# A change to a kernel

A Trainium2 kernel in raw Bass. Each change is traced through the code before it is run; then its result is given, and at the end why.

## The inputs

The reference program's inputs, by name, type and shape:

~~~text
x: float32 [8, 128, 128]
ctx_1024: float32 [8, 77, 128]
cond_1024: float32 [8, 128]
mask_BxS2_bf1: bool [8, 77]
mask_SxS_bk0: bool [128, 128]
L0_xcond_Wq: float32 [128, 128]
L0_xcond_bq: float32 [128]
L0_xcond_Wkv: float32 [128, 256]
L0_xcond_bkv: float32 [256]
L0_xcond_Wp: float32 [128, 128]
L0_xcond_bp: float32 [128]
L0_xcond_Wss_q: float32 [128, 256]
L0_xcond_bss_q: float32 [256]
L0_xcond_Wss_kv: float32 [128, 256]
L0_xcond_bss_kv: float32 [256]
L1_xcond_adaLN_W: float32 [128, 1152]
L1_xcond_adaLN_b: float32 [1152]
L1_xcond_norm1_w: float32 [128]
L1_xcond_qkv_W: float32 [128, 384]
L1_xcond_attn_out_W: float32 [128, 128]
L1_xcond_normc_w: float32 [128]
L1_xcond_cq_W: float32 [128, 128]
L1_xcond_ck_W: float32 [128, 128]
L1_xcond_cv_W: float32 [128, 128]
L1_xcond_co_W: float32 [128, 128]
L1_xcond_norm2_w: float32 [128]
L1_xcond_mlp_W1: float32 [128, 512]
L1_xcond_mlp_b1: float32 [512]
L1_xcond_mlp_W2: float32 [512, 128]
L1_xcond_mlp_b2: float32 [128]
L2_xcond_W_mod: float32 [128, 768]
L2_xcond_b_mod: float32 [768]
L2_xcond_W_qkv: float32 [128, 384]
L2_xcond_b_qkv: float32 [384]
L2_xcond_W_proj: float32 [128, 128]
L2_xcond_b_proj: float32 [128]
L2_xcond_W_qc: float32 [128, 128]
L2_xcond_b_qc: float32 [128]
L2_xcond_W_kvc: float32 [128, 256]
L2_xcond_b_kvc: float32 [256]
L2_xcond_W_cproj: float32 [128, 128]
L2_xcond_b_cproj: float32 [128]
L2_xcond_W_mlp1: float32 [128, 512]
L2_xcond_b_mlp1: float32 [512]
L2_xcond_W_mlp2: float32 [512, 128]
L2_xcond_b_mlp2: float32 [128]
L3_xcond_ln1_w: float32 [256, 128]
L3_xcond_ln1_b: float32 [256]
L3_xcond_ln2_w: float32 [256, 128]
L3_xcond_ln2_b: float32 [256]
L3_xcond_ln3_w: float32 [256, 128]
L3_xcond_ln3_b: float32 [256]
L3_xcond_qkv_w: float32 [384, 128]
L3_xcond_sa_out_w: float32 [128, 128]
L3_xcond_q_w: float32 [128, 128]
L3_xcond_k_w: float32 [128, 128]
L3_xcond_v_w: float32 [128, 128]
L3_xcond_ca_out_w: float32 [128, 128]
L3_xcond_ffn_w1: float32 [512, 128]
L3_xcond_ffn_b1: float32 [512]
L3_xcond_ffn_w2: float32 [128, 512]
L3_xcond_ffn_b2: float32 [128]
~~~

## The kernel

This version passes the check below.

~~~python
from contextlib import ExitStack
import numpy as np
import concourse.bass as bass
from concourse import mybir
F32 = mybir.dt.float32
BF16 = mybir.dt.bfloat16
ALU = mybir.AluOpType
ACT = mybir.ActivationFunctionType
AX_X = mybir.AxisListType.X
P = 128
B, T, D = 8, 128, 128
TC = 77
H, HD = 16, 8
NCH = 2
CB = B // NCH
CW = CB * T
XW = CB * TC
FF = 4
SCALE = float(HD) ** -0.5
BIG = float(2.0 ** 100)
EXP_LN_SET = "natural_log_exp_and_others"
ATTN = [(0, False), (1, True), (1, False), (2, True), (2, False), (3, True), (3, False)]
NA = len(ATTN)
NE = NA * NCH
QUADS = 4
PHASE_QUADS = CB * QUADS
MODS = ["L0q", "L0kv", "L1sa", "L1x", "L1m", "L2a", "L2m", "L3n1", "L3n2", "L3n3"]
GATES = ["L1sa", "L1x", "L1m", "L2a", "L2m"]
NM, NG = len(MODS), len(GATES)
NM0 = 2
ROWS = ([("scale", n) for n in MODS[:NM0]] + [("shift", n) for n in MODS[:NM0]] + [("scale", n) for n in MODS[NM0:]]
        + [("shift", n) for n in MODS[NM0:]] + [("gate", n) for n in GATES])
ROW = {r: i for i, r in enumerate(ROWS)}
NR, NR0 = len(ROWS), 2 * NM0
MOD_OF_SILU = ["L0q", "L0kv", "L2a", "L2m"]
BCOLS = ["zero", "L0bq", "L0bk", "L0bv", "L0bp", "L2bq", "L2bk", "L2bv", "L2bproj", "L2bqc", "L2bkc", "L2bvc", "L2bcp",
         "L1b2", "L2b2", "L3b2"] + [f"L{l}b1_{j}" for l in (1, 2, 3) for j in range(FF)]
BC = {n: i for i, n in enumerate(BCOLS)}
NBC = len(BCOLS)
WBLOCKS = {
    0: ["q", "k", "v", "o"],
    1: ["sq", "sqr", "sk", "skr", "sv", "so", "xq", "xk", "xv", "xo"] + [f"up{j}" for j in range(FF)] + [f"dn{j}" for j in range(FF)],
    2: ["sq", "sk", "sv", "so", "xq", "xk", "xv", "xo"] + [f"up{j}" for j in range(FF)] + [f"dn{j}" for j in range(FF)],
    3: ["sq", "sqr", "sk", "skr", "sv", "so", "xq", "xqr", "xk", "xkr", "xv", "xo"] + [f"up{j}" for j in range(FF)] + [f"dn{j}" for j in range(FF)],
}
WCOL = {}
for _l in WBLOCKS:
    for _n in WBLOCKS[_l]:
        WCOL[(_l, _n)] = 128 * len(WCOL)
NW = 128 * len(WCOL)
WSPAN = {l: (WCOL[(l, WBLOCKS[l][0])], WCOL[(l, WBLOCKS[l][-1])] + 128) for l in WBLOCKS}
CONSTS = {"center": 128, "mean": 128, "headmask": 4, "groupscale": 4, "ident": 128, "ones": 128,
          "cos": 128, "sin": 128, "cos2": 128, "sin2": 128}
CCOL, NC = {}, 0
for _n, _w in CONSTS.items():
    CCOL[_n] = (NC, NC + _w)
    NC += _w
NC0 = CCOL["ident"][0]
NS = B + NR + NM - NM0 + NBC
def dense_steps(f):
    a, c = divmod(f, NCH)
    steps = []
    def norm(src, mod, eps):
        steps.extend([dict(kind="center", src=src, c=c), dict(kind="var", src=src, mod=mod, eps=eps, c=c)])
    def proj(dst, layer, name, mode, src="xn", width=CW, **more):
        steps.append(dict(kind="proj", dst=dst, w=(layer, name), mode=mode, src=src, width=width, c=c, **more))
        if mode == "rope":
            steps.append(dict(kind="proj", dst=dst, w=(layer, name + "r"), mode="rope2", src=src, width=width, c=c, **more))
    def post(a_done):
        layer, own = ATTN[a_done]
        gate = {(1, True): "L1sa", (1, False): "L1x", (2, True): "L2a"}.get((layer, own))
        w = (layer, "o" if layer == 0 else "so" if own else "xo")
        steps.append(dict(kind="post", w=w, gate=gate, bias={0: 0, 3: 1, 4: 2}.get(a_done, "zero"), c=c))
    def mlp(layer, mod, gate):
        norm("x", mod, 1e-6 if layer == 2 else 1e-5)
        steps.extend(dict(kind="up", layer=layer, j=j, c=c) for j in range(FF))
        steps.append(dict(kind="gelu", layer=layer, c=c))
        steps.append(dict(kind="down", layer=layer, gate=gate, bias=f"L{layer}b2", c=c))
    def value(src, name, n):
        steps.append(dict(kind="v", w=(layer, name), src=src, n=n, c=c))
    layer, own = ATTN[a] if a < NA else (None, None)
    if layer == 0:
        norm("ctx", "L0kv", 1e-5)
        proj("k", 0, "k", "bias", bias="L0bk", width=XW)
        value("xn", "v", TC)
    elif layer is not None and not own:
        if layer == 1:
            proj("k", 1, "xk", "bias", src="ctx", bias="zero", width=XW)
        elif layer == 2:
            norm("ctx", None, 1e-6)
            proj("k", 2, "xk", "bias", bias="L2bkc", width=XW)
        else:
            proj("k", 3, "xk", "rope", src="ctx", tabs=("cos", "sin"), width=XW, period=TC)
        value("xn" if layer == 2 else "ctx", "xv", TC)
    if a > 0:
        post(a - 1)
    if a == 3:
        mlp(1, "L1m", "L1m")
    if a == 5:
        mlp(2, "L2m", "L2m")
    if a == NA:
        mlp(3, "L3n3", None)
        return steps
    norm("x", {0: "L0q", 1: "L1sa", 2: "L1x", 3: "L2a", 4: None, 5: "L3n1", 6: "L3n2"}[a], 1e-6 if layer == 2 else 1e-5)
    if not own:
        if layer == 0:
            proj("q", 0, "q", "bias", bias="L0bq")
        elif layer == 1:
            proj("q", 1, "xq", "any")
        elif layer == 2:
            proj("q", 2, "xq", "bias", bias="L2bqc")
        else:
            proj("q", 3, "xq", "rope", tabs=("cos", "sin"), period=T)
        return steps
    if layer == 2:
        proj("q", 2, "sq", "bias", bias="L2bq")
        proj("k", 2, "sk", "bias", bias="L2bk")
    else:
        tabs = ("cosq", "sinq", "cos2", "sin2") if layer == 1 else ("cos", "sin", "cos", "sin")
        proj("q", layer, "sq", "rope", tabs=tabs[0:2], period=T)
        proj("k", layer, "sk", "rope", tabs=tabs[2:4], period=T)
    value("xn", "sv", T)
    return steps
DIVIDE_SLOT = 1
FIRST_SLOT, LAST_SLOT = 0, 12
def pause(before, kind):
    if before is None:
        return 0.0
    if kind == "center":
        return W_X if before in ("post", "down") else 1.0
    if before == "var":
        return W_XN
    if kind == "var":
        return W_VAR
    return {"gelu": 0.0, "down": W_DOWN, "up": W_UP}.get(kind, 1.0)
W_X, W_XN, W_VAR, W_DOWN, W_UP = 2.0, 2.0, 1.0, 2.0, 1.0
def slots_of(steps):
    times, before, t = [], None, 0.0
    for s in steps:
        t += pause(before, s["kind"])
        times.append(t)
        before = s["kind"]
    room = LAST_SLOT + 0.999 - FIRST_SLOT
    slots = [int(FIRST_SLOT + at * room / max(t, 1.0)) for at in times]
    slots = [min(max(v, 0), LAST_SLOT) for v in slots]
    low = 0
    for i, s in enumerate(steps):
        low = max(low, slots[i], DIVIDE_SLOT + 1 if s["kind"] == "post" else 0)
        slots[i] = low
    return slots
def plan():
    count = dict(use=0, norm=0, rope=0, qraw=0, kraw=0, post=0, mlp=0, up=0)
    posts = [0] * NCH
    lists = []
    xn_reader = -1
    for f in range(NE + NCH):
        steps = dense_steps(f)
        slots = [[] for _ in range(PHASE_QUADS)]
        for s, at in zip(steps, slots_of(steps)):
            slots[at].append(s)
            s["phase"] = f
            kind = s["kind"]
            if kind != "gelu":
                s["use"] = count["use"]
                count["use"] += 1
            s["norm"] = count["norm"] - (kind == "var")
            s["xn_reader"] = xn_reader
            if kind == "center":
                count["norm"] += 1
                s["x_posts"] = count["post"]
            if kind == "up" or s.get("src") == "xn":
                xn_reader = s["use"]
            if s.get("mode") in ("rope", "rope2"):
                s["rope"] = count["rope"]
                count["rope"] += s["mode"] == "rope2"
            if kind == "proj" and s["mode"] in ("bias", "any"):
                s["raw"] = count[s["dst"] + "raw"]
                count[s["dst"] + "raw"] += 1
            if kind in ("post", "down"):
                s["post"] = count["post"]
                count["post"] += 1
                posts[s["c"]] = count["post"]
            s["mlp"] = count["mlp"]
            count["mlp"] += kind == "down"
        lists.append(slots)
    return lists, posts
def blocks_kernel(nc, xT, ctxT, small, wmod, weights, consts, mask, maskT, cmaskT, cmask, outT):
    lists, last_posts = plan()
    with ExitStack() as stack:
        def sb(name, shape, dt=F32):
            return stack.enter_context(nc.sbuf_tensor(name, shape, dt))
        def ps(name):
            return stack.enter_context(nc.psum_tensor(name, [P, 512], F32))
        def sem(name):
            return stack.enter_context(nc.semaphore(name))
        x = sb("x", [P, B * T])
        ctx = sb("ctx", [P, B * TC])
        smalls = sb("smalls", [P, NS])
        cond, bm = smalls[:, 0:B], smalls[:, B:B + NR]
        nwt, bc = smalls[:, B + NR:NS - NBC], smalls[:, NS - NBC:NS]
        wm = sb("wm", [P, NR * 128])
        w = sb("w", [P, NW])
        cst = sb("cst", [P, NC])
        m8 = sb("m8", [P, T], mybir.dt.uint8)
        mT8 = sb("mT8", [P, T], mybir.dt.uint8)
        cmT8 = sb("cmT8", [TC, B], mybir.dt.uint8)
        cm8 = sb("cm8", [P, B * TC], mybir.dt.uint8)
        silu = sb("silu", [P, B])
        mod = sb("mod", [P, NR, B])
        pcol = sb("pcol", [P, 3])
        epst = sb("epst", [P, 2])
        mf = sb("mf", [P, T])
        mTf = sb("mTf", [P, T])
        cmTf = sb("cmTf", [TC, B])
        cmf = sb("cmf", [P, B, TC])
        anyq = sb("anyq", [P, T])
        cosq = sb("cosq", [P, T])
        sinq = sb("sinq", [P, T])
        anyc = sb("anyc", [P, B])
        noanyc = sb("noanyc", [P, B])
        anyr = sb("anyr", [P, 1])
        noany = sb("noany", [P, 1])
        mb = sb("mb", [P, T], BF16)
        cb = sb("cb", [P, B, TC], BF16)
        identb = sb("identb", [P, 128], BF16)
        sq = sb("sq", [P, CW])
        lnv = sb("lnv", [P, CW])
        rstd = sb("rstd", [P, CW])
        xhat = sb("xhat", [P, CW])
        xn = sb("xn", [P, CW])
        ropea = sb("ropea", [P, CW])
        ropeb = sb("ropeb", [P, CW])
        qraw = sb("qraw", [P, CW])
        kraw = sb("kraw", [P, CW])
        delta = sb("delta", [P, CW])
        hid = sb("hid", [P, FF, CW])
        qz = [sb(f"qz{c}", [P, QUADS, CW]) for c in range(NCH)]
        kbd = [sb(f"kbd{c}", [P, 4, CW]) for c in range(NCH)]
        vpad = [sb(f"vpad{c}", [P, CB, 4, 4, 32]) for c in range(NCH)]
        oT = [sb(f"oT{c}", [P, CW]) for c in range(NCH)]
        rmax = sb("rmax", [P, 8, 4])
        weights_q = sb("weights_q", [P, 3, 512])
        sums = sb("sums", [P, 2, H])
        inverse = sb("inverse", [P, H])
        inverse8 = sb("inverse8", [P, 2, P])
        probs = sb("probs", [P, 2, QUADS, 512])
        inverseT = sb("inverseT", [P, 128])
        scores = [ps(f"scores{i}") for i in range(3)]
        turned = [ps(f"turned{i}") for i in range(2)]
        av = ps("av")
        dense = [ps(f"dense{i}") for i in range(2)]
        x_loaded = [sem(f"x_loaded{c}") for c in range(NCH)]
        ctx_loaded = sem("ctx_loaded")
        small_loaded = sem("small_loaded")
        masks_loaded = sem("masks_loaded")
        wm_loaded = [sem(f"wm_loaded{i}") for i in range(2)]
        consts_loaded = [sem(f"consts_loaded{i}") for i in range(2)]
        w_loaded = [sem(f"w_loaded{l}") for l in range(4)]
        stored = sem("stored")
        silu_ready = sem("silu_ready")
        masks_ready = sem("masks_ready")
        eps_ready = sem("eps_ready")
        mod0_summed = sem("mod0_summed")
        tables_summed = sem("tables_summed")
        setup_chain = sem("setup_chain")
        setup_done = sem("setup_done")
        vpad_zero = sem("vpad_zero")
        dense_full = [sem(f"dense_full{i}") for i in range(2)]
        dense_empty = [sem(f"dense_empty{i}") for i in range(2)]
        sq_ready = sem("sq_ready")
        lnv_ready = sem("lnv_ready")
        rstd_ready = sem("rstd_ready")
        xhat_ready = sem("xhat_ready")
        xn_ready = sem("xn_ready")
        rope_halves = sem("rope_halves")
        rope_summed = sem("rope_summed")
        qraw_ready = sem("qraw_ready")
        kraw_ready = sem("kraw_ready")
        q_ready = sem("q_ready")
        k_ready = sem("k_ready")
        v_ready = sem("v_ready")
        x_ready = sem("x_ready")
        hidden_raw = sem("hidden_raw")
        hidden_ready = sem("hidden_ready")
        scores_ready = sem("scores_ready")
        max_ready = sem("max_ready")
        exp_ready = sem("exp_ready")
        turned_ready = sem("turned_ready")
        probs_ready = sem("probs_ready")
        av_ready = sem("av_ready")
        inverse_ready = sem("inverse_ready")
        inverse8_ready = sem("inverse8_ready")
        inverseT_ready = sem("inverseT_ready")
        out_ready = sem("out_ready")
        def wcol(key):
            return w[:, WCOL[key]:WCOL[key] + 128]
        def const(name):
            return cst[:, CCOL[name][0]:CCOL[name][1]]
        def tab(name):
            return {"cosq": cosq, "sinq": sinq}[name][:, :] if name in ("cosq", "sinq") else const(name)
        def chunk(name, c):
            if name == "x":
                return x[:, c * CW:(c + 1) * CW]
            if name == "ctx":
                return ctx[:, c * XW:(c + 1) * XW]
            return None
        def width_of(s):
            return XW if s["src"] == "ctx" else CW
        def wait_dense_full(eng, use):
            eng.wait_ge(dense_full[use % 2], use // 2 + 1)
        def post_bias(s):
            return pcol[:, s["bias"]:s["bias"] + 1] if isinstance(s["bias"], int) else bc[:, BC[s["bias"]]:BC[s["bias"]] + 1]
        def nk_of(n):
            return T if ATTN[n // PHASE_QUADS // NCH][1] else TC
        NQ = NE * PHASE_QUADS
        NU = NQ // QUADS
        block = stack.enter_context(nc.Block())
        @block.sync
        def _(sp):
            def weights_of(l):
                lo, hi = WSPAN[l]
                sp.dma_start(w[:, lo:hi], weights[:, lo:hi]).then_inc(w_loaded[l], 16)
            sp.dma_start(smalls[:, :], small).then_inc(small_loaded, 16)
            sp.dma_start(cst[:, 0:NC0], consts[:, 0:NC0]).then_inc(consts_loaded[0], 16)
            sp.dma_start(x[:, 0:CW], xT[:, 0:CW]).then_inc(x_loaded[0], 16)
            sp.dma_start(wm[:, 0:NR0 * 128], wmod[:, 0:NR0 * 128]).then_inc(wm_loaded[0], 16)
            weights_of(0)
            sp.dma_start(ctx[:, :], ctxT).then_inc(ctx_loaded, 16)
            sp.dma_start(cst[:, NC0:NC], consts[:, NC0:NC]).then_inc(consts_loaded[1], 16)
            sp.dma_start(x[:, CW:2 * CW], xT[:, CW:2 * CW]).then_inc(x_loaded[1], 16)
            sp.dma_start(m8[:, :], mask).then_inc(masks_loaded, 16)
            sp.dma_start(mT8[:, :], maskT).then_inc(masks_loaded, 16)
            sp.dma_start(cmT8[:, :], cmaskT).then_inc(masks_loaded, 16)
            sp.dma_start(cm8[:, :], cmask.to_broadcast([P, B * TC])).then_inc(masks_loaded, 16)
            sp.dma_start(wm[:, NR0 * 128:NR * 128], wmod[:, NR0 * 128:NR * 128]).then_inc(wm_loaded[1], 16)
            for l in (2, 1, 3):
                weights_of(l)
            for c in range(NCH):
                sp.wait_ge(x_ready, last_posts[c])
                sp.dma_start(outT[:, c * CW:(c + 1) * CW], x[:, c * CW:(c + 1) * CW]).then_inc(stored, 16)
            sp.wait_ge(stored, 16 * NCH)
        @block.tensor
        def _(pe):
            def modulations(rows):
                for t in rows:
                    src = silu[:, :] if ROWS[t][1] in MOD_OF_SILU else cond
                    mm = pe.matmul(av[:, B * t:B * t + B], wm[:, 128 * t:128 * t + 128], src, start=True, stop=True)
                return mm
            def setup_layer0():
                pe.wait_ge(small_loaded, 16)
                pe.wait_ge(silu_ready, 1)
                pe.wait_ge(wm_loaded[0], 16)
                modulations(range(NR0)).then_inc(mod0_summed, 1)
            def setup_rest():
                pe.wait_ge(wm_loaded[1], 16)
                modulations(range(NR0, NR))
                pe.wait_ge(w_loaded[2], 16)
                for t, (key, bias) in enumerate([((0, "o"), "L0bv"), ((2, "so"), "L2bv"), ((2, "xo"), "L2bvc")]):
                    pe.matmul(av[:, B * NR + t:B * NR + t + 1], wcol(key), bc[:, BC[bias]:BC[bias] + 1], start=True, stop=True)
                pe.wait_ge(masks_ready, 2)
                pe.matmul(av[:, 256:256 + T], const("ones"), mTf[:, :], start=True, stop=True)
                pe.matmul(av[:, 256 + T:256 + T + B], const("ones")[0:TC, :], cmTf[:, :], start=True, stop=True).then_inc(tables_summed, 1)
            def step(s):
                kind = s["kind"]
                if kind == "gelu":
                    return
                use, c = s["use"], s["c"]
                bank = dense[use % 2]
                if use >= 2:
                    pe.wait_ge(dense_empty[use % 2], use // 2)
                if kind == "center":
                    if s["src"] == "x":
                        pe.wait_ge(consts_loaded[0], 16)
                        pe.wait_ge(x_loaded[c], 16)
                        if s["x_posts"]:
                            pe.wait_ge(x_ready, s["x_posts"])
                    else:
                        pe.wait_ge(ctx_loaded, 16)
                    mm = pe.matmul(bank[:, 0:width_of(s)], const("center"), chunk(s["src"], c), start=True, stop=True)
                elif kind == "var":
                    pe.wait_ge(sq_ready, s["norm"] + 1)
                    mm = pe.matmul(bank[:, 0:width_of(s)], const("mean"), sq[:, 0:width_of(s)], start=True, stop=True)
                elif kind == "proj":
                    pe.wait_ge(w_loaded[s["w"][0]], 16)
                    if s["src"] == "xn":
                        pe.wait_ge(xn_ready, s["norm"])
                    src = chunk("ctx", c) if s["src"] == "ctx" else xn[:, 0:s["width"]]
                    mm = pe.matmul(bank[:, 0:s["width"]], wcol(s["w"]), src, start=True, stop=True)
                elif kind == "v":
                    if s["src"] == "xn":
                        pe.wait_ge(xn_ready, s["norm"])
                    n = s["n"]
                    src = chunk("ctx", c) if s["src"] == "ctx" else xn[:, 0:CB * n]
                    for b in range(CB):
                        mm = pe.matmul(bank[0:n, 128 * b:128 * b + 128], src[:, n * b:n * b + n], wcol(s["w"]), start=True, stop=True)
                elif kind == "post":
                    pe.wait_ge(out_ready, CB * (s["phase"] - NCH + 1))
                    mm = pe.matmul(bank[:, :], wcol(s["w"]), oT[c][:, :], start=True, stop=True)
                elif kind == "up":
                    pe.wait_ge(xn_ready, s["norm"])
                    mm = pe.matmul(bank[:, :], wcol((s["layer"], f"up{s['j']}")), xn[:, :], start=True, stop=True)
                elif kind == "down":
                    pe.wait_ge(hidden_ready, s["mlp"] + 1)
                    for j in range(FF):
                        mm = pe.matmul(bank[:, :], wcol((s["layer"], f"dn{j}")), hid[:, j, :], start=(j == 0), stop=(j == FF - 1))
                mm.then_inc(dense_full[use % 2], 1)
            def score(n):
                e, g, b = n // PHASE_QUADS, n % QUADS, n // QUADS % CB
                c, nk = e % NCH, nk_of(n)
                layer, own = ATTN[e // NCH]
                if g == 0:
                    pe.wait_ge(q_ready, n // QUADS + 1)
                    pe.wait_ge(k_ready, n // QUADS + 1)
                if n >= 3:
                    pe.wait_ge(exp_ready, n - 2)
                out = scores[n % 3][:, 0:4 * nk].rearrange("p (h k) -> p h k", h=4)
                masked = layer == 1
                mm = pe.matmul(out, qz[c][:, g, T * b:T * b + T], kbd[c][:, :, nk * b:nk * b + nk], start=True, stop=not masked)
                if masked and own:
                    mm = pe.matmul(out, identb[:, :], mb[:, None, :].to_broadcast([P, 4, T]), start=False, stop=True)
                elif masked:
                    bb = c * CB + b
                    mm = pe.matmul(out, identb[:, :], cb[:, bb:bb + 1, :].to_broadcast([P, 4, TC]), start=False, stop=True)
                mm.then_inc(scores_ready, 1)
            def turn(n):
                nk = nk_of(n)
                pe.wait_ge(exp_ready, n + 1)
                if n >= 2:
                    pe.wait_ge(probs_ready, n - 1)
                for i in range(4):
                    mm = pe.transpose(turned[n % 2][0:nk, 128 * i:128 * i + 128], weights_q[:, n % 3, nk * i:nk * i + nk], const("ident"))
                mm.then_inc(turned_ready, 1)
            def weigh(u):
                e, b = u // CB, u % CB
                c, nk = e % NCH, nk_of(u * QUADS)
                pe.wait_ge(probs_ready, QUADS * (u + 1))
                if b == 0:
                    pe.wait_ge(v_ready, e + 1)
                if u >= 1:
                    pe.wait_ge(out_ready, u)
                for i in range(4):
                    for g in range(QUADS):
                        pe.matmul(av[32 * g:32 * g + 32, 0:128], vpad[c][0:nk, b, g, i, :], probs[0:nk, u % 2, g, 128 * i:128 * i + 128],
                                  start=(i == 0), stop=(i == 3), skip_group_check=True)
                pe.wait_ge(inverse8_ready, u + 1)
                mm = pe.matmul(av[:, 128:256], inverse8[:, u % 2, :], const("ident"), start=True, stop=True)
                mm.then_inc(av_ready, 1)
            setup_layer0()
            for slot in lists[0]:
                for s in slot:
                    step(s)
            for n in range(3):
                score(n)
            pe.wait_ge(consts_loaded[1], 16)
            for e in range(NE):
                for j in range(PHASE_QUADS):
                    n = e * PHASE_QUADS + j
                    turn(n)
                    if n + 3 < NQ:
                        score(n + 3)
                    for s in lists[e + 1][j]:
                        step(s)
                    if n % QUADS == 0 and n:
                        if n == QUADS:
                            pe.wait_ge(setup_done, 1)
                        weigh(n // QUADS - 1)
                    if n == 1:
                        setup_rest()
            weigh(NU - 1)
            for slot in lists[NE + 1]:
                for s in slot:
                    step(s)
        @block.scalar
        def _(act):
            def step(s):
                kind, c = s["kind"], s["c"]
                if kind == "gelu":
                    act.wait_ge(hidden_raw, FF * (s["mlp"] + 1))
                    func = ACT.Gelu if s["layer"] == 3 else ACT.Gelu_apprx_tanh
                    act.activation(hid[:, :, :], hid[:, :, :], func).then_inc(hidden_ready, 1)
                    act.preload_act_table_set(EXP_LN_SET)
                    return
                if s.get("mode") in ("rope", "rope2", "any") or kind in ("post", "down"):
                    return
                use = s["use"]
                bank = dense[use % 2]
                wait_dense_full(act, use)
                if kind == "center":
                    wd = width_of(s)
                    act.activation(sq[:, 0:wd], bank[:, 0:wd], ACT.Square).then_inc(sq_ready, 1)
                elif kind == "var":
                    wd = width_of(s)
                    eps = epst[:, 1:2] if s["eps"] == 1e-6 else epst[:, 0:1]
                    act.activation(lnv[:, 0:wd], bank[:, 0:wd], ACT.Ln, bias=eps).then_inc(dense_empty[use % 2], 1)
                    act.wait_ge(dense_empty[use % 2], use // 2 + 1)
                    if s["norm"]:
                        act.wait_ge(xhat_ready, s["norm"])
                    act.activation(rstd[:, 0:wd], lnv[:, 0:wd], ACT.Exp, scale=-0.5).then_inc(rstd_ready, 1)
                elif kind == "proj":
                    wd = s["width"]
                    bias = bc[:, BC[s["bias"]]:BC[s["bias"]] + 1]
                    dst = qraw if s["dst"] == "q" else kraw
                    if s["phase"]:
                        act.wait_ge(q_ready if s["dst"] == "q" else k_ready, CB * s["phase"])
                    act.activation(dst[:, 0:wd], bank[:, 0:wd], ACT.Identity, bias=bias).then_inc(dense_empty[use % 2], 1)
                    act.wait_ge(dense_empty[use % 2], use // 2 + 1)
                    act.sem_inc(qraw_ready if s["dst"] == "q" else kraw_ready, 1)
                elif kind == "v":
                    n = s["n"]
                    if s["phase"] < NCH:
                        act.wait_ge(vpad_zero, s["phase"] + 1)
                    else:
                        act.wait_ge(av_ready, CB * (s["phase"] - 1))
                    rows = vpad[c][0:n, :, :, :, :].rearrange("p b g i r -> p (b g) (i r)")
                    dst = diagonal(rows)
                    src = bank[0:n, :].rearrange("p (a i d) -> p a i d", i=4, d=HD)
                    act.activation(dst, src, ACT.Copy).then_inc(dense_empty[use % 2], 1)
                    act.wait_ge(dense_empty[use % 2], use // 2 + 1)
                    act.sem_inc(v_ready, 1)
                elif kind == "up":
                    b1 = BC[f"L{s['layer']}b1_{s['j']}"]
                    act.activation(hid[:, s["j"], :], bank[:, :], ACT.Identity, bias=bc[:, b1:b1 + 1]).then_inc(dense_empty[use % 2], 1)
                    act.wait_ge(dense_empty[use % 2], use // 2 + 1)
                    act.sem_inc(hidden_raw, 1)
            def diagonal(rows):
                ap = rows[:, :, 0:4 * (32 + HD) - 32].copy() if hasattr(rows, "copy") else rows
                return bass.AP(tensor=rows.tensor, offset=rows.offset, ap=[list(rows.ap[0]), list(rows.ap[1]), [32 + HD, 4], [1, HD]])
            def exps(n):
                nk, u = nk_of(n), n // QUADS
                act.wait_ge(max_ready, n + 1)
                if n >= 3:
                    act.wait_ge(turned_ready, n - 2)
                if n % QUADS == 0 and u >= 2:
                    act.wait_ge(inverse_ready, u - 1)
                for i in range(4):
                    h = 4 * (n % QUADS) + i
                    ins = act.activation(weights_q[:, n % 3, nk * i:nk * i + nk], scores[n % 3][:, nk * i:nk * i + nk], ACT.Exp,
                                         bias=rmax[:, n % 8, i:i + 1], accum_out=sums[:, u % 2, h:h + 1])
                ins.then_inc(exp_ready, 1)
            act.wait_ge(small_loaded, 16)
            act.activation(silu[:, :], cond, ACT.Silu).then_inc(silu_ready, 1)
            act.preload_act_table_set(EXP_LN_SET)
            act.wait_ge(eps_ready, 1)
            for slot in lists[0]:
                for s in slot:
                    step(s)
            exps(0)
            for e in range(NE):
                for j in range(PHASE_QUADS):
                    n = e * PHASE_QUADS + j
                    if n + 1 < NQ:
                        exps(n + 1)
                    for s in lists[e + 1][j]:
                        step(s)
            for slot in lists[NE + 1]:
                for s in slot:
                    step(s)
        @block.vector
        def _(dve):
            linked = [0]
            def link(ins):
                linked[0] += 1
                ins.then_inc(setup_chain, 1)
                dve.wait_ge(setup_chain, linked[0])
            def setup_layer0():
                dve.memset(epst[:, 0:1], 1e-5)
                link(dve.memset(epst[:, 1:2], 1e-6))
                dve.sem_inc(eps_ready, 1)
                dve.wait_ge(small_loaded, 16)
                dve.wait_ge(mod0_summed, 1)
                link(dve.tensor_tensor(mod[:, 0:NR0, :], av[:, 0:NR0 * B].rearrange("p (t b) -> p t b", b=B),
                                       bm[:, 0:NR0, None].to_broadcast([P, NR0, B]), ALU.add))
                link(dve.tensor_scalar(mod[:, 0:NM0, :], mod[:, 0:NM0, :], 1.0, None, ALU.add))
                dve.wait_ge(consts_loaded[0], 16)
            def setup_masks():
                dve.wait_ge(masks_loaded, 4 * 16)
                dve.tensor_copy(mTf[:, :], mT8[:, :]).then_inc(masks_ready, 1)
                dve.tensor_copy(cmTf[:, :], cmT8[:, :]).then_inc(masks_ready, 1)
                dve.tensor_copy(mf[:, :], m8[:, :])
                link(dve.tensor_copy(cmf[:, :, :], cm8[:, :].rearrange("p (b k) -> p b k", b=B)))
                dve.wait_ge(consts_loaded[1], 16)
                link(dve.tensor_copy(identb[:, :], const("ident")))
                link(dve.tensor_reduce(anyr[:, :], mf[:, :], AX_X, ALU.max))
                link(dve.tensor_scalar(noany[:, :], anyr[:, :], -1.0, 1.0, ALU.mult, ALU.add))
                link(dve.tensor_scalar(mf[:, :], mf[:, :], noany[:, 0:1], -1.0, ALU.max, ALU.add))
                link(dve.tensor_scalar(mb[:, :], mf[:, :], BIG, None, ALU.mult))
            def setup_rest():
                dve.wait_ge(tables_summed, 1)
                link(dve.tensor_scalar(anyq[:, :], av[:, 256:256 + T], 1.0, None, ALU.min))
                link(dve.tensor_scalar(anyc[:, :], av[:, 256 + T:256 + T + B], 1.0, None, ALU.min))
                dve.tensor_tensor(cosq[:, :], const("cos2"), anyq[:, :], ALU.mult)
                link(dve.tensor_tensor(sinq[:, :], const("sin2"), anyq[:, :], ALU.mult))
                link(dve.tensor_scalar(noanyc[:, :], anyc[:, :], -1.0, 1.0, ALU.mult, ALU.add))
                link(dve.tensor_tensor(cmf[:, :, :], cmf[:, :, :], noanyc[:, :, None].to_broadcast([P, B, TC]), ALU.max))
                link(dve.tensor_scalar(cb[:, :, :], cmf[:, :, :], -1.0, BIG, ALU.add, ALU.mult))
                link(dve.tensor_tensor(mod[:, NR0:NR, :], av[:, NR0 * B:NR * B].rearrange("p (t b) -> p t b", b=B),
                                       bm[:, NR0:NR, None].to_broadcast([P, NR - NR0, B]), ALU.add))
                scales = mod[:, NR0:NR0 + NM - NM0, :]
                link(dve.scalar_tensor_tensor(out=scales, in0=scales, scalar=1.0,
                                              in1=nwt[:, :, None].to_broadcast([P, NM - NM0, B]), op0=ALU.add, op1=ALU.mult))
                for t, bias in enumerate(["L0bp", "L2bproj", "L2bcp"]):
                    link(dve.tensor_tensor(pcol[:, t:t + 1], av[:, NR * B + t:NR * B + t + 1], bc[:, BC[bias]:BC[bias] + 1], ALU.add))
                dve.sem_inc(setup_done, 1)
            def spread(dst, raw, mask, nt, ready):
                for b in range(CB):
                    dve.tensor_tensor(dst[:, :, nt * b:nt * b + nt], raw[:, None, nt * b:nt * b + nt].to_broadcast([P, 4, nt]),
                                      mask[:, :, None].to_broadcast([P, 4, nt]), ALU.mult).then_inc(ready, 1)
            def step(s):
                kind, c, mode = s["kind"], s["c"], s.get("mode")
                if kind == "var":
                    wd = width_of(s)
                    per = wd // CB
                    use = s["use"] - 1
                    dve.wait_ge(rstd_ready, s["norm"] + 1)
                    if s["xn_reader"] >= 0:
                        wait_dense_full(dve, s["xn_reader"])
                    plain = s["mod"] is None
                    dst = xn if plain else xhat
                    dve.tensor_tensor(dst[:, 0:wd], dense[use % 2][:, 0:wd], rstd[:, 0:wd], ALU.mult).then_inc(dense_empty[use % 2], 1)
                    dve.wait_ge(dense_empty[use % 2], use // 2 + 1)
                    dve.sem_inc(xhat_ready, 1)
                    if plain:
                        dve.sem_inc(xn_ready, 1)
                        return
                    scale, shift = ROW[("scale", s["mod"])], ROW[("shift", s["mod"])]
                    for b in range(CB):
                        bb = c * CB + b
                        ins = dve.tensor_scalar(xn[:, per * b:per * b + per], xhat[:, per * b:per * b + per],
                                                mod[:, scale, bb:bb + 1], mod[:, shift, bb:bb + 1], ALU.mult, ALU.add)
                    ins.then_inc(xn_ready, 1)
                    return
                if kind in ("post", "down"):
                    use = s["use"]
                    bank, xs = dense[use % 2], chunk("x", c)
                    wait_dense_full(dve, use)
                    if s["gate"] is None:
                        dve.scalar_tensor_tensor(out=xs, in0=bank[:, :], scalar=post_bias(s), in1=xs, op0=ALU.add, op1=ALU.add)\
                           .then_inc(dense_empty[use % 2], 1)
                        dve.wait_ge(dense_empty[use % 2], use // 2 + 1)
                        dve.sem_inc(x_ready, 1)
                        return
                    gates = mod[:, ROW[("gate", s["gate"])], c * CB:(c + 1) * CB, None].to_broadcast([P, CB, T])
                    dve.scalar_tensor_tensor(out=delta[:, :].rearrange("p (b t) -> p b t", b=CB), in0=bank[:, :].rearrange("p (b t) -> p b t", b=CB),
                                             scalar=post_bias(s), in1=gates, op0=ALU.add, op1=ALU.mult).then_inc(dense_empty[use % 2], 1)
                    dve.wait_ge(dense_empty[use % 2], use // 2 + 1)
                    dve.tensor_tensor(xs, xs, delta[:, :], ALU.add).then_inc(x_ready, 1)
                    return
                if kind != "proj":
                    return
                if s["dst"] == "k" and mode == "bias":
                    dve.wait_ge(kraw_ready, s["raw"] + 1)
                    spread(kbd[c], kraw, const("headmask"), s["width"] // CB, k_ready)
                if mode == "bias":
                    return
                use = s["use"]
                bank = dense[use % 2]
                wait_dense_full(dve, use)
                if mode == "any":
                    dve.wait_ge(q_ready, CB * s["phase"])
                    dve.tensor_tensor(qraw[:, :].rearrange("p (b t) -> p b t", b=CB), bank[:, :].rearrange("p (b t) -> p b t", b=CB),
                                      anyc[:, c * CB:(c + 1) * CB, None].to_broadcast([P, CB, T]), ALU.mult).then_inc(dense_empty[use % 2], 1)
                    dve.wait_ge(dense_empty[use % 2], use // 2 + 1)
                    dve.sem_inc(qraw_ready, 1)
                    return
                wd, period = s["width"], s["period"]
                if mode == "rope" and s["rope"]:
                    dve.wait_ge(rope_summed, s["rope"])
                dst = ropea if mode == "rope" else ropeb
                t = tab(s["tabs"][mode == "rope2"])[:, 0:period]
                dve.tensor_tensor(dst[:, 0:wd].rearrange("p (b t) -> p b t", t=period), bank[:, 0:wd].rearrange("p (b t) -> p b t", t=period),
                                  t[:, None, :].to_broadcast([P, CB, period]), ALU.mult).then_inc(dense_empty[use % 2], 1)
                dve.wait_ge(dense_empty[use % 2], use // 2 + 1)
                dve.sem_inc(rope_halves, 1)
                if mode == "rope2" and s["dst"] == "k":
                    if s["phase"]:
                        dve.wait_ge(k_ready, CB * s["phase"])
                    dve.tensor_tensor(kraw[:, 0:wd], ropea[:, 0:wd], ropeb[:, 0:wd], ALU.add).then_inc(rope_summed, 1)
                    dve.wait_ge(rope_summed, s["rope"] + 1)
                    spread(kbd[c], kraw, const("headmask"), period, k_ready)
            def row_max(n):
                nk = nk_of(n)
                dve.wait_ge(scores_ready, n + 1)
                dve.tensor_reduce(rmax[:, n % 8, :], scores[n % 3][:, 0:4 * nk].rearrange("p (h k) -> p h k", h=4),
                                  AX_X, ALU.max, negate=True).then_inc(max_ready, 1)
            def fetch(n):
                nk, u = nk_of(n), n // QUADS
                dve.wait_ge(turned_ready, n + 1)
                if n % QUADS == 0 and u >= 2:
                    dve.wait_ge(av_ready, u - 1)
                dve.tensor_copy(probs[0:nk, u % 2, n % QUADS, :], turned[n % 2][0:nk, :]).then_inc(probs_ready, 1)
            def invert(u):
                dve.wait_ge(exp_ready, QUADS * (u + 1))
                if u >= 2:
                    dve.wait_ge(av_ready, u - 1)
                if u >= 1:
                    dve.wait_ge(inverse8_ready, u)
                dve.reciprocal(inverse[:, :], sums[:, u % 2, :]).then_inc(inverse_ready, 1)
                dve.wait_ge(inverse_ready, u + 1)
                dve.tensor_copy(inverse8[:, u % 2, :].rearrange("p (h d) -> p h d", d=HD), inverse[:, :, None].to_broadcast([P, H, HD]))\
                   .then_inc(inverse8_ready, 1)
            def divide(u):
                e, b = u // CB, u % CB
                dve.wait_ge(av_ready, u + 1)
                if u >= 1:
                    dve.wait_ge(out_ready, u)
                dve.tensor_copy(inverseT[:, :], av[:, 128:256]).then_inc(inverseT_ready, 1)
                dve.wait_ge(inverseT_ready, u + 1)
                dve.tensor_tensor(oT[e % NCH][:, T * b:T * b + T], av[:, 0:128], inverseT[:, :], ALU.mult).then_inc(out_ready, 1)
            setup_layer0()
            for slot in lists[0]:
                for s in slot:
                    step(s)
            row_max(0)
            row_max(1)
            for e in range(NE):
                for j in range(PHASE_QUADS):
                    n = e * PHASE_QUADS + j
                    if n + 2 < NQ:
                        row_max(n + 2)
                    if n:
                        fetch(n - 1)
                    if n % QUADS == 0 and n:
                        invert(n // QUADS - 1)
                    if n:
                        for s in lists[(n - 1) // PHASE_QUADS + 1][(n - 1) % PHASE_QUADS]:
                            step(s)
                    if n == 1:
                        setup_masks()
                    if n == 3:
                        setup_rest()
                    if n % QUADS == DIVIDE_SLOT and n > QUADS:
                        divide(n // QUADS - 1)
            for s in lists[NE][PHASE_QUADS - 1]:
                step(s)
            fetch(NQ - 1)
            invert(NU - 1)
            divide(NU - 1)
            for slot in lists[NE + 1]:
                for s in slot:
                    step(s)
        @block.gpsimd
        def _(pool):
            def step(s):
                if s["kind"] != "proj" or s["dst"] != "q" or s["mode"] == "rope":
                    return
                c = s["c"]
                if s["mode"] == "rope2":
                    pool.wait_ge(rope_halves, 2 * (s["rope"] + 1))
                    if s["phase"]:
                        pool.wait_ge(q_ready, CB * s["phase"])
                    pool.tensor_tensor(qraw[:, :], ropea[:, :], ropeb[:, :], ALU.add).then_inc(rope_summed, 1)
                    pool.wait_ge(rope_summed, s["rope"] + 1)
                else:
                    pool.wait_ge(qraw_ready, s["raw"] + 1)
                for b in range(CB):
                    pool.tensor_tensor(qz[c][:, :, T * b:T * b + T], qraw[:, None, T * b:T * b + T].to_broadcast([P, QUADS, T]),
                                       const("groupscale")[:, :, None].to_broadcast([P, QUADS, T]), ALU.mult).then_inc(q_ready, 1)
            for c in range(NCH):
                pool.memset(vpad[c][:, :, :, :, :], 0.0).then_inc(vpad_zero, 1)
            pool.wait_ge(consts_loaded[0], 16)
            for slots in lists:
                for slot in slots:
                    for s in slot:
                        step(s)
def host_consts():
    p = np.arange(P)
    h, d = p // HD, p % HD
    inv = (1.0 / 10000.0 ** (np.arange(0, HD, 2, dtype=np.float32) / HD)).astype(np.float32)
    ang = (np.arange(T, dtype=np.float32)[None, :] * inv[d % 4][:, None]).astype(np.float32)
    cos, sin = np.cos(ang).astype(np.float32), np.sin(ang).astype(np.float32)
    sin = np.where((d < 4)[:, None], -sin, sin).astype(np.float32)
    half = T // 2
    parts = {
        "center": np.eye(P, dtype=np.float32) - np.float32(1.0 / D),
        "mean": np.full((P, P), 1.0 / D, np.float32),
        "ident": np.eye(P, dtype=np.float32),
        "ones": np.ones((P, P), np.float32),
        "headmask": (h[:, None] % 4 == np.arange(4)[None, :]).astype(np.float32),
        "groupscale": (h[:, None] // 4 == np.arange(4)[None, :]).astype(np.float32) * np.float32(SCALE),
        "cos": cos, "sin": sin,
        "cos2": np.concatenate([cos[:, :half]] * 2, 1), "sin2": np.concatenate([sin[:, :half]] * 2, 1),
    }
    return np.concatenate([parts[n] for n in CONSTS], 1)
def kernel(**inputs):
    import concourse.bacc as bacc
    from concourse.bass_utils import run_bass_kernel_spmd
    g = {n: np.asarray(v) for n, v in inputs.items()}
    L0, L1, L2, L3 = ({n[9:]: v for n, v in g.items() if n.startswith(f"L{l}_xcond_")} for l in range(4))
    def cols(wt, i, size=128):
        return wt[:, size * i:size * i + size]
    def swapped(wt):
        return wt.reshape(wt.shape[0], H, 2, HD // 2)[:, :, ::-1, :].reshape(wt.shape[0], H * HD)
    aw, mw = L1["adaLN_W"], L2["W_mod"]
    ab, mb_ = L1["adaLN_b"].reshape(9, 128).T, L2["b_mod"].reshape(6, 128).T
    lw = {n: L3[f"ln{n}_w"].T for n in (1, 2, 3)}
    lb = {n: L3[f"ln{n}_b"].reshape(2, 128).T for n in (1, 2, 3)}
    def both(half):
        one, six = (1, 0)[half], (1, 0)[half]
        ws = [cols(L0["Wss_q"], half), cols(L0["Wss_kv"], half), cols(aw, one), cols(aw, 3 + one), cols(aw, 6 + one),
              cols(mw, six), cols(mw, 3 + six)] + [cols(lw[n], half) for n in (1, 2, 3)]
        bs = [L0["bss_q"].reshape(2, 128).T[:, half], L0["bss_kv"].reshape(2, 128).T[:, half], ab[:, one], ab[:, 3 + one], ab[:, 6 + one],
              mb_[:, six], mb_[:, 3 + six]] + [lb[n][:, half] for n in (1, 2, 3)]
        return ws, bs
    sw, sbias = both(0)
    hw, hbias = both(1)
    gw = [cols(aw, 2), cols(aw, 5), cols(aw, 8), cols(mw, 2), cols(mw, 5)]
    gbias = [ab[:, 2], ab[:, 5], ab[:, 8], mb_[:, 2], mb_[:, 5]]
    one = np.ones(128, np.float32)
    def rope_qkv(wt, names):
        return {names[0]: cols(wt, 0), names[0] + "r": swapped(cols(wt, 0)), names[1]: cols(wt, 1), names[1] + "r": swapped(cols(wt, 1)), names[2]: cols(wt, 2)}
    def mlp(up, down):
        return {**{f"up{j}": cols(up, j) for j in range(FF)}, **{f"dn{j}": down[128 * j:128 * j + 128] for j in range(FF)}}
    wl = {
        0: dict(q=L0["Wq"], k=cols(L0["Wkv"], 0), v=cols(L0["Wkv"], 1), o=L0["Wp"]),
        1: dict(**rope_qkv(L1["qkv_W"], ("sq", "sk", "sv")), so=L1["attn_out_W"], xq=L1["cq_W"], xk=L1["ck_W"], xv=L1["cv_W"],
                xo=L1["co_W"], **mlp(L1["mlp_W1"], L1["mlp_W2"])),
        2: dict(sq=cols(L2["W_qkv"], 0), sk=cols(L2["W_qkv"], 1), sv=cols(L2["W_qkv"], 2), so=L2["W_proj"], xq=L2["W_qc"],
                xk=cols(L2["W_kvc"], 0), xv=cols(L2["W_kvc"], 1), xo=L2["W_cproj"], **mlp(L2["W_mlp1"], L2["W_mlp2"])),
        3: dict(**rope_qkv(L3["qkv_w"].T, ("sq", "sk", "sv")), so=L3["sa_out_w"].T, xq=L3["q_w"].T, xqr=swapped(L3["q_w"].T),
                xk=L3["k_w"].T, xkr=swapped(L3["k_w"].T), xv=L3["v_w"].T, xo=L3["ca_out_w"].T, **mlp(L3["ffn_w1"].T, L3["ffn_w2"].T)),
    }
    b_of = {"zero": np.zeros(128, np.float32), "L0bq": L0["bq"], "L0bk": L0["bkv"][:128], "L0bv": L0["bkv"][128:], "L0bp": L0["bp"],
            "L2bq": L2["b_qkv"][:128], "L2bk": L2["b_qkv"][128:256], "L2bv": L2["b_qkv"][256:], "L2bproj": L2["b_proj"],
            "L2bqc": L2["b_qc"], "L2bkc": L2["b_kvc"][:128], "L2bvc": L2["b_kvc"][128:], "L2bcp": L2["b_cproj"],
            "L1b2": L1["mlp_b2"], "L2b2": L2["b_mlp2"], "L3b2": L3["ffn_b2"]}
    for l, v in ((1, L1["mlp_b1"]), (2, L2["b_mlp1"]), (3, L3["ffn_b1"])):
        for j in range(FF):
            b_of[f"L{l}b1_{j}"] = v[128 * j:128 * j + 128]
    def rows(of_scale, of_shift, of_gate):
        return of_scale[:NM0] + of_shift[:NM0] + of_scale[NM0:] + of_shift[NM0:] + of_gate
    small = [g["cond_1024"].T, np.stack(rows(sbias, hbias, gbias), 1), np.stack([L1["norm1_w"], L1["normc_w"], L1["norm2_w"]] + [one] * 5, 1),
             np.stack([b_of[n] for n in BCOLS], 1)]
    arrays = {
        "xT": g["x"].reshape(B * T, D).T,
        "ctxT": g["ctx_1024"].reshape(B * TC, D).T,
        "small": np.concatenate(small, 1),
        "wmod": np.concatenate(rows(sw, hw, gw), 1),
        "weights": np.concatenate([wl[l][n] for l in WBLOCKS for n in WBLOCKS[l]], 1),
        "consts": host_consts(),
        "mask": g["mask_SxS_bk0"],
        "maskT": g["mask_SxS_bk0"].T,
        "cmaskT": g["mask_BxS2_bf1"].T,
        "cmask": g["mask_BxS2_bf1"].reshape(1, B * TC),
    }
    arrays = {n: np.ascontiguousarray(v) for n, v in arrays.items()}
    nc = bacc.Bacc("TRN2", target_bir_lowering=False, num_devices=1)
    args = [nc.dram_tensor(f"{n}_dram", v.shape, mybir.dt.from_np(v.dtype), kind="ExternalInput").ap() for n, v in arrays.items()]
    out = nc.dram_tensor("outT_dram", [D, B * T], F32, kind="ExternalOutput").ap()
    blocks_kernel(nc, *args, out)
    r = run_bass_kernel_spmd(nc, [{f"{n}_dram": v for n, v in arrays.items()}], core_ids=[0])
    return np.ascontiguousarray(r.results[0]["outT_dram"].T).reshape(B, T, D)
~~~

## The check

Each version is built for the chip and then run in the instruction-level simulator with its race detector on. The run must end, and the outputs must be finite and agree with the reference within bounds. A version can fail by a data race, a semaphore race, a deadlock, NaN or inf, wrong values, a read of memory that it has not written, or a refusal by the build. The simulator fills memory that was never written with NaN and refuses most reads of bytes that still belong to an earlier tile.

## Change 1, to the kernel above

~~~diff
--- before.py
+++ after.py
@@ -122,7 +122,7 @@
     value("xn", "sv", T)
     return steps
 DIVIDE_SLOT = 1
-FIRST_SLOT, LAST_SLOT = 0, 12
+FIRST_SLOT, LAST_SLOT = 1, 13
 def pause(before, kind):
     if before is None:
         return 0.0
~~~

### Trace

1. The diff has one hunk: `FIRST_SLOT, LAST_SLOT = 0, 12` becomes `1, 13`. Only `slots_of` reads these names, so the hunk alters which `j` of a phase each dense step is issued at on PE, ACT and DVE. It touches the `dense` banks' timing and the waits on `q_ready`, `k_ready`, `v_ready` and `out_ready`. Shapes, tile sizes and increments are unchanged, and so is the order of `use` numbers.

2. Index range first. `room = LAST_SLOT + 0.999 - FIRST_SLOT` is 12.999 in both versions. The last step has `at == t`, so its slot is int(1 + 12.999) = 13, and the clamp to 13 leaves it. `slots` has `PHASE_QUADS` = 4*4 = 16 entries, so index 13 exists. No out-of-range access.

3. Slots for f = 1 (a = 0, c = 1, layer 0, cross). Steps: center ctx, var, proj k, v, center x, var, proj q. Times from `pause`: 0, 1, 3, 4, 5, 6, 8. There is no post because a = 0. With 12.999/8 = 1.6249 per unit the new slots are 1, 2, 5, 7, 9, 10, 13; the old ones were 0, 1, 4, 6, 8, 9, 12. `use` numbers stay 7 to 13 in the same order.

4. Does the shift hurt the divide constraint? `post` in phase f waits `out_ready` >= 4*(f-1). For f = e+1 that is 4e, given by `divide(4e-1)` on DVE at j = 1. Its `av_ready` comes from `weigh(4e-1)`, which PE issues at j = 0 after the slot 0 steps. `low = max(low, slots[i], DIVIDE_SLOT + 1 ...)` still holds posts at slot 2 or later, and moving later steps only adds distance. This suspicion closes.

5. Does a step have to be issued before some score? In the PE loop each `j` runs `turn(n)`, then `score(n + 3)`, then `for s in lists[e + 1][j]: step(s)`. `score` has, for g == 0, `pe.wait_ge(q_ready, n // QUADS + 1)` and the same on `k_ready`. The first score of phase e+1 is number 16(e+1), issued at j = 13, ahead of the slot 13 steps. The projections for phase e+1 live in `lists[e + 1]`. Under the old limit they were all issued by j = 12, so the old limit was exactly enough.

6. Run e = 0, j = 13, n = 13. `turn(13)` goes first: `exp_ready` >= 14 needs ACT's `exps(13)`, issued at its j = 12, and `max_ready` 14 comes from DVE's `row_max(13)` at n = 11. `probs_ready` >= 12 comes from `fetch(11)` at DVE n = 12. These can all be met. Then `score(16)` has g = 0 and waits `q_ready` >= 5 and `k_ready` >= 5.

7. Count `q_ready`. Pool's `step` increments it CB = 4 times per query projection. `lists[0]` holds one, giving 4. The fifth comes from f = 1's proj q, which Pool starts after `qraw_ready` >= 2. That increment is ACT's, after `wait_dense_full(act, 13)`, meaning `dense_full[1]` >= 7. Its producer is PE's matmul for use 13, in slot 13, issued after `score(16)` on the same queue. No other code increments `q_ready`.

8. Could another engine or PE reordering supply it? The matmul for use 13 stands behind PE's own `wait_ge`. The Trainium skill's TensorE page states that matmuls stay in program order and only weight loads are pulled ahead. So PE waits for an increment that depends on its own later instruction. `k_ready` is no help: k sits in slot 5 and reaches 8, but the `q_ready` wait is unmet.

9. Does anything break earlier? At j = 1 PE now issues the slot 1 center (use 7) before `setup_rest()`. It waits `dense_empty[1]` >= 3, met by uses 1, 3, 5 of `lists[0]`. `masks_ready` comes from `setup_masks` at DVE n = 1, with nothing in slot 0 before it. At slots 2 to 10 the readers keep their waits: `sq_ready` and `rstd_ready` are tied to `norm`, `xn_reader` and the `dense_empty` counts to `use`, not to slots. `weigh(2)` at n = 12 waits `inverse8_ready` 3, which DVE's `invert(2)` gives at n = 12. No race or unwritten read appears on this path.

10. Remaining phases: cross phases end in proj q, so the same cycle would recur. Own phases end in v, read by `weigh` in the next phase; they are never reached with the first cycle in place.

11. Forecast: a certain deadlock on every schedule, with PE stuck at `score(16)` waiting for `q_ready` 5 while proj q of phase 1 is queued behind it. No other fault was found before it.

Verdict before the run: it deadlocks (chance of passing: 2 in 100).

### Result

The version deadlocked.

~~~text
DeadlockException: Deadlock detected!
simulate(): machine quiescent with 15 timeline(s) still parked — deadlock:
  Core 0: ACT waits for PE, PE waits for PL, PL waits for ACT.
  Core 0: ACT is stuck at I-3919 (EventSemaphore, just before kernel.py:505): dense_full1 (Sem123) is 6 and must be >= 7. PE I-347 (Matmult, kernel.py:388) would add 1, but comes 3 instructions after I-342, where PE is stuck; 66 more instruct
~~~

## Trying a fix

Steps 5 to 7 found it: ACT stuck at `dense_full1` 6, needing 7, awaits proj q's Matmult I-347, three behind PE's stuck I-342; the message is cut. A repair must put score-feeding projections before `score(16)`: `LAST_SLOT` 12 does, for every phase, and the later `FIRST_SLOT` stays.

~~~diff
--- before.py
+++ after.py
@@ -123,5 +123,5 @@
     return steps
 DIVIDE_SLOT = 1
-FIRST_SLOT, LAST_SLOT = 1, 13
+FIRST_SLOT, LAST_SLOT = 1, 12
 def pause(before, kind):
     if before is None:
~~~

The range is now 11.999 slots, so f = 1's proj q lands in slot 12, before `score(16)`. Layer 2's own k also returns to slot 12; in slot 13 DVE would reach its `spread` only after the `row_max` of a score that needs it, so reordering PE alone would not suffice. Steps crowd slightly, but same-slot waits need only scores already issued. Order, counts and memory stay unchanged; some risk remains in the new interleaving. Chance of passing: 93 in 100.

The patched version passed the check.

The run confirms that ending at slot 12 removes the cycle; it was not run on a chip. The patch cures the fault and keeps the later first slot, but takes back the later last one, also for steps that feed no score. Capping only the `proj` steps at 12 in `slots_of` is another place to mend, untried. The PE reordering that the forecast rules out was not run either.

## Why change 1 failed

The rule comes from the loop order in the code: each trip of PE issues `score(n + 3)` before its dense steps, so a phase's query and key projections must be issued by trip 12 of the phase before. The old last slot met that limit exactly.

A chip would hang too (not run): the waits cannot be met, which the Trainium skill's page on debugging hangs lists as a cause.

The trace in hindsight. Steps 5 to 8 decided it, and they hold.

The result agrees with step 9 that nothing fails before this point in the simulator. The recurrence in later cross phases in step 10 is not run. For own phases that step looks only at v: it misses that layer 2's own k and the second projection of layer 3's own k also land in slot 13, since int(1 + 16 * 12.999 / 17) and int(1 + 18 * 12.999 / 19) are both 13, where `spread` comes after the `row_max` of a score that needs it. The patched version moves both back to slot 12 as well.

To carry over. When a change moves work to a later slot of a software pipeline, find the in-order queue's first wait on that work's result and check that the producer is still issued before it, counting the order of statements within one trip, on each engine that the result passes through.
